# A change to a kernel

A Trainium2 kernel in raw Bass. Each change is traced through the code before it is run; then its result is given, and at the end why.

## The inputs

From the reference program:

~~~python
kernel_name = 'mk_decoder_preln_d1_seqx_r2_042e71'
~~~

The reference program's inputs, by name, type and shape:

~~~text
x: float32 [2, 2048, 512]
ctx_1024: float32 [2, 77, 512]
mask_BxS2_bk0: bool [2, 77]
L0_attn_Wq: float32 [512, 512]
L0_attn_bq: float32 [512]
L0_attn_Wk: float32 [512, 512]
L0_attn_bk: float32 [512]
L0_attn_Wv: float32 [512, 512]
L0_attn_bv: float32 [512]
L0_xattn_Wq: float32 [512, 32]
L0_xattn_bq: float32 [32]
L0_xattn_Wk: float32 [512, 32]
L0_xattn_bk: float32 [32]
L0_xattn_Wv: float32 [512, 32]
L0_xattn_bv: float32 [32]
L0_xattn_Wout: float32 [512, 512]
L0_xattn_bout: float32 [512]
L0_ffn_Wg: float32 [8, 512]
L0_ffn_W1: float32 [8, 512, 2048]
L0_ffn_W2: float32 [8, 1024, 512]
~~~

## The kernel

This version passes the check below. Parts that the changes do not touch are left out, as marked.

~~~python
from contextlib import ExitStack
import concourse.bass as bass
from concourse import mybir
F32 = mybir.dt.float32
F32R = mybir.dt.float32r
BF16 = mybir.dt.bfloat16
U32 = mybir.dt.uint32
I32 = mybir.dt.int32
U8 = mybir.dt.uint8
ALU = mybir.AluOpType
ACT = mybir.ActivationFunctionType
AX = mybir.AxisListType
P = 128
D = 512
KC = D // P
NB, S = 2, 2048
N = NB * S
GT = 512
NG = S // GT
TI = GT // P
H, HD = 8, 64
PAIRS = H // 2
HW = HD + 1
PW = 2 * HW
CK, XH = 77, 32
BR = 33
PADW = 96
EX, TOPK, INNER = 8, 2, 1024
CAP = int(N * TOPK * 1.25 / EX)
ET = CAP // P
FJ = INNER // P
W1P, W2P = FJ, FJ // 2
WP = W1P + W2P
STG = 4
CHUNKS = [4, 4, 2]
QA = NG - 2
JOBS = [2 * TI if g < QA else TI for g in range(NG)]
FIRST = [sum(JOBS[:g]) for g in range(NG)]
JA, JT = sum(JOBS), NG * 2 * TI
JB = JT - JA
POS = TI * PADW
SLOTS = EX * CAP
PHANTOM = CAP
TRASH = SLOTS + PHANTOM
TABLE = TRASH + N * TOPK
LN_EPS, Z_EPS, SIG_EPS = 1e-5, 1e-6, 1e-8
DVE_B, POOL_B = 123, 19
def decoder(nc, x, wq, wk, wv, bq, bk, bv, ctxT, xwqT, xbq, xwk, xbk, xwv4, xbv4, wout, bout,
            mask, wg, w1, w2, out):
    x3d = nc.dram_tensor("x3_rows", (N + P, D), F32, kind="Internal").ap()
    table = nc.dram_tensor("slot_table", (TABLE, 2), U32, kind="Internal").ap()
    base = 16512
    front_at, ffn_at, keep_at = [0], [0], [0]
    def place(name, shape, dt, cursor):
        size = 2 if dt == BF16 else 1 if dt == U8 else 4
        for n in shape[1:]:
            size *= n
        t = nc.alloc_sbuf_tensor_at(name, list(shape), dt, offset=base + cursor[0])
        cursor[0] += (size + 31) // 32 * 32
        return t
    def keep(name, shape, dt=F32):
        return place(name, shape, dt, keep_at)
    ident = keep("ident", [P, P])
    tri = keep("tri", [P, P], BF16)
    onesb = keep("onesb", [P, P], BF16)
    ones = keep("ones", [P, P])
    ones_r = keep("ones_r", [BR, P], F32R)
    bq_c = keep("bq_c", [P, KC])
    bq_neg = keep("bq_neg", [P, KC])
    bk_rows = keep("bk_rows", [BR, D])
    bk_parts = keep("bk_parts", [BR, D], F32R)
    bv_row = keep("bv_row", [1, D])
    ksum_row = keep("ksum_row", [1, D])
    wqk = keep("wqk", [P, KC, NB * PADW])
    wgp = keep("wgp", [P, KC, PADW])
    sbias = keep("sbias", [P, NB, CK])
    maskf = keep("maskf", [P, NB, CK])
    kv = keep("kv", [P, PAIRS, PW])
    half_neg = keep("half_neg", [P, TI])
    half_pos = keep("half_pos", [P, TI])
    iota8 = keep("iota8", [P, EX])
    iota8i = keep("iota8i", [P, EX], I32)
    tok = keep("tok", [P, TI, TOPK])
    toki = keep("toki", [P, TI, TOPK], I32)
    trash = keep("trash", [P, TI, TOPK])
    trashi = keep("trashi", [P, TI, TOPK], I32)
    carry = keep("carry", [P, EX])
    st, mv = ([keep(f"{n}{q}", [P, TI, w]) for q in range(2)] for n, w in (("st", 6), ("mv", 2)))
    var_e, rstd, neg_mean, shift = ([keep(f"{n}{q}", [P, TI]) for q in range(2)]
# ... lines 90 to 126 left out
    def fr(name, shape, dt=F32):
        return place(name, shape, dt, front_at)
    wq_hi, wq_lo, wk_hi, wk_lo = (fr(n, [P, KC, D], F32R) for n in ("wq_hi", "wq_lo", "wk_hi", "wk_lo"))
    x_in = fr("x_in", [P, TI, D])
    xn = fr("xn", [P, TI, D])
# ... lines 132 to 158 left out
    def alias(name, shape, dt, at):
        return place(name, shape, dt, [at])
# ... lines 161 to 170 left out
    wout_sb = place("wout_sb", [P, KC, D], F32, s_at)
# ... lines 172 to 179 left out
    bout_sb = place("bout_sb", [1, D], F32, s_at)
    mask_sb = place("mask_sb", [P, NB * CK], U8, s_at)
    wg_sb = place("wg_sb", [P, KC, EX], F32, s_at)
# ... lines 183 to 186 left out
    def ff(name, shape, dt=F32):
        return place(name, shape, dt, ffn_at)
# ... lines 189 to 202 left out
    with ExitStack() as ctx:
        pg = ctx.enter_context(nc.psum_tensor("pg", [P, 4, 512], F32))
        pt = [ctx.enter_context(nc.psum_tensor(f"pt{i}", [P, 512], F32)) for i in range(2)]
        pj = [ctx.enter_context(nc.psum_tensor(f"pj{i}", [P, 512], F32)) for i in range(2)]
        def sem(name):
            return ctx.enter_context(nc.semaphore(name))
        s_xattn_in = sem("xattn_weights_loaded")
        s_wout_in = sem("wout_mask_wg_loaded")
        s_wk_in = sem("wk_loaded")
        s_wq_in = sem("wq_loaded")
# ... lines 213 to 219 left out
        s_xset = sem("xattn_psum_ready")
        s_xev = sem("xattn_copied")
        s_vpev = sem("vp_copied")
        s_init = sem("dram_initialised")
# ... lines 224 to 258 left out
        s_s = sem("scores_psum_ready")
        s_sev = sem("scores_copied")
        s_s2 = sem("score_stats_ready")
        s_sig = sem("sigma_ready")
# ... lines 263 to 267 left out
        s_lgp = sem("logits_psum_ready")
        s_lgev = sem("logits_copied")
        s_gd = sem("gate_diff_ready")
        s_ge = sem("gate_exp_ready")
        s_hot = sem("onehot_ready")
        s_pos = sem("positions_psum_ready")
        s_posev = sem("positions_copied")
        s_dest = sem("slots_ready")
        s_scat = sem("slots_written")
        s_st = sem("x2_x3_stored")
        s_meta = sem("meta_ready")
        s_wst = [sem(f"w_piece_loaded{i}") for i in range(STG)]
        s_w_hi = sem("w_hi_ready")
        s_w_lo = sem("w_lo_ready")
        s_etab = sem("expert_table_loaded")
        s_etc = sem("expert_table_copied")
        s_xg = sem("rows_gathered")
        s_xet = sem("xe_psum_ready")
        s_xehi = sem("xe_hi_ready")
        s_xelo = sem("xe_lo_ready")
        s_h = sem("h_psum_ready")
        s_gl = sem("gelu_ready")
        s_hp = sem("gelu_gate_ready")
        s_hghi = sem("hg_hi_ready")
        s_hglo = sem("hg_lo_ready")
        s_y = sem("expert_out_psum_ready")
        s_yev = sem("expert_out_scaled")
        s_add = sem("rows_added")
        x_g = x.rearrange("(b g i p) d -> b g p i d", b=NB, g=NG, i=TI, p=P)
        out_g = out[0:N, :].rearrange("(b g i p) d -> b g p i d", b=NB, g=NG, i=TI, p=P)
        x3_g = x3d[0:N, :].rearrange("(b g i p) d -> b g p i d", b=NB, g=NG, i=TI, p=P)
        table_t = table[0:TRASH, :].rearrange("(t p) w -> p t w", p=P)
        XATTN_LOADS, WOUT_LOADS, WK_LOADS, WQ_LOADS, WV_LOADS = 7, 4, 3, 2, 2
        def batch_of(view, b):
            return view[bass.ds(b, 1)].rearrange("o g p i d -> (o g) p i d")
        block = ctx.enter_context(nc.Block())
        def wait(engine, semaphore, value):
            engine.wait_ge(semaphore, value)
        def wait_alone(engine, semaphore, value):
            if not isinstance(value, int):
                engine.to_reg(value)
            engine.wait_ge(s_const, 2)
            engine.wait_ge(semaphore, value)
        @block.sync
        def _(sp):
            xattn = ((ctx_sb[:], ctxT), (xwk_sb[:], xwk), (xwv_sb[:], xwv4), (xbk_sb[:], xbk),
                     (xbv_sb[:], xbv4), (xwqT_sb[:], xwqT), (xbq_sb[:], xbq))
            for dst, src in xattn:
                sp.dma_start(dst, src).then_inc(s_xattn_in, 16)
            sp.dma_start(x_in[:], x_g[0, 0]).then_inc(s_xin, 16)
            for dst, src in ((wk_raw[:], wk.rearrange("(k p) n -> p k n", p=P)),
                             (bk_rows[0:1, :], bk), (bk_rows[BR - 1:BR, :], bk)):
                sp.dma_start(dst, src).then_inc(s_wk_in, 16)
            for dst, src in ((wq_raw[:], wq.rearrange("(k p) n -> p k n", p=P)), (bq_c[:], bq)):
                sp.dma_start(dst, src).then_inc(s_wq_in, 16)
            for dst, src in ((wout_sb[:], wout.rearrange("(k p) n -> p k n", p=P)), (bout_sb[:], bout),
                             (wg_sb[:], wg), (mask_sb[:], mask.partition_broadcast(P))):
                sp.dma_start(dst, src).then_inc(s_wout_in, 16)
            for dst, src in ((wv_sb[:], wv.rearrange("(k p) n -> p k n", p=P)), (bv_row[:], bv)):
                sp.dma_start(dst, src).then_inc(s_wv_in, 16)
            sp.wait_ge(s_const, 1)
            sp.dma_start(table_t, tabinit[:].bitcast(U32)).then_inc(s_init, 16)
            sp.wait_ge(s_vpev, NB)
            sp.wait_ge(s_xev, 3)
            sp.wait_ge(s_init, 16)
            with sp.Fori(0, NB) as b:
                x_b = batch_of(x_g, b)
                out_b, x3_b = batch_of(out_g, b), batch_of(x3_g, b)
                for g in range(1, NG):
                    sp.wait_ge(s_xn, b * NG + g)
                    sp.dma_start(x_in[:], x_b[g]).then_inc(s_xin, 16)
                for g in range(2):
                    sp.dma_start(xr[g][:], x_b[g]).then_inc(s_xr, 16)
                    wait_alone(sp, s_xr, b * 16 * NG + 16 * (g + 1))
                wait_alone(sp, s_xn, b * NG + NG)
                with sp.If(b < NB - 1):
                    sp.dma_start(x_in[:], x_g[NB - 1, 0]).then_inc(s_xin, 16)
                sp.wait_ge(s_kv, b + 1)
                sp.dma_start(xr[2][:], x_b[2]).then_inc(s_xr, 16)
                wait_alone(sp, s_xr, b * 16 * NG + 48)
                for g in range(NG):
                    sp.wait_ge(s_x2t, (b * NG + g + 1) * TI)
                    sp.dma_start(out_b[g], xr[g % 3][:]).then_inc(s_st, 16)
                    sp.wait_ge(s_xn3, (b * NG + g + 1) * TI)
                    sp.dma_start(x3_b[g], xn3[:]).then_inc(s_st, 16)
                    wait_alone(sp, s_st, b * 32 * NG + 32 * (g + 1))
                    if g + 3 < NG:
                        sp.dma_start(xr[g % 3][:], x_b[g + 3]).then_inc(s_xr, 16)
            def piece(e, s):
                if s < W1P:
                    return w1[e, s]
                return w2[e].rearrange("(q f p) n -> q p f n", q=W2P, p=P)[s - W1P]
            def dst(s):
                t = stage[s % STG]
                return t[:] if s < W1P else t[:].rearrange("p (f n) -> p f n", f=2)
            sp.wait_ge(s_kv, NB)
            for s in range(WP):
                if s == W1P:
                    sp.wait_ge(s_scat, 16 + 16 * TI * TOPK * NB * NG)
                    sp.dma_start(etab_next[:], table_t[:, 0:ET]).then_inc(s_etab, 16)
                if s >= STG:
                    sp.wait_ge(s_w_lo, s - STG + 1)
                sp.dma_start(dst(s), piece(0, s)).then_inc(s_wst[s % STG], 16)
            with sp.Fori(1, EX) as e:
                sp.wait_ge(s_etc, e)
                sp.dma_start(etab_next[:], table_t[:, bass.ds(e * ET, ET)]).then_inc(s_etab, 16)
                for s in range(WP):
                    sp.wait_ge(s_w_lo, e * WP + s - STG + 1)
                    if s < W1P:
                        src = w1[bass.ds(e, 1), s].rearrange("o p n -> (o p) n")
                    else:
                        src = w2[bass.ds(e, 1)].rearrange("o (q f p) n -> (o q) p f n",
                                                          q=W2P, p=P)[s - W1P]
                    sp.dma_start(dst(s), src).then_inc(s_wst[s % STG], 16)
            sp.wait_ge(s_etc, EX)
            sp.dma_start(etab_next[:], table_t[:, EX * ET:(EX + 1) * ET]).then_inc(s_etab, 16)
# ... lines 384 to 386 left out
        def _(pool):
            p = nc.gpsimd
            n = [0]
            def step(ins):
                n[0] += 1
                ins.then_inc(s_pself, 1)
                pool.wait_ge(s_pself, n[0])
# ... lines 394 to 404 left out
            p.memset(wqk[:], 0.0)
            p.memset(wgp[:], 0.0)
            p.memset(half_neg[:], -0.5)
            p.memset(half_pos[:], 0.5)
            p.memset(carry[:], 0.0)
            p.memset(zero8[:], 0.0)
            p.memset(metaf[:], 0.0)
            p.iota(iota8i[:], pattern=[[1, EX]], base=0, channel_multiplier=0)
            p.iota(toki[:], pattern=[[P, TI], [0, TOPK]], base=0, channel_multiplier=1)
            p.iota(trashi[:], pattern=[[TOPK * P, TI], [P, TOPK]], base=TRASH,
                   channel_multiplier=1).then_inc(s_const, 1)
            pool.wait_ge(s_const, 1)
            p.dma_start(x3d[N:N + P, :], zrow[:]).then_inc(s_scat, 16)
            p.dma_start(out[N:N + P, :], zrow[:]).then_inc(s_add, 16)
            def first_rstd(b):
                wait_alone(pool, s_stat, b * 2 * NG + 1)
                p.tensor_scalar(var_e[0][:], mv[0][:, :, 1], LN_EPS, None, ALU.add).then_inc(s_pfirst, 1)
                wait_alone(pool, s_pfirst, b + 1)
                p.tensor_tensor(rstd[0][:], var_e[0][:], half_neg[:], ALU.pow).then_inc(s_rstd, 1)
# ... lines 424 to 427 left out
            with pool.Fori(0, NB) as b:
                n[0] = 0
                def link(ins):
                    n[0] += 1
                    ins.then_inc(s_pool, 1)
                    wait_alone(pool, s_pool, b * POOL_B + n[0])
                ns = [0]
                def inverse_std(q):
                    link(p.tensor_scalar(var_e[q][:], mv[q][:, :, 1], LN_EPS, None, ALU.add))
                    return p.tensor_tensor(rstd[q][:], var_e[q][:], half_neg[:], ALU.pow)
                def shift_of(q):
                    return p.tensor_tensor(shift[q][:], neg_mean[q][:], rstd[q][:], ALU.mult)
                def rsqrt_var():
                    ns[0] += 1
                    wait_alone(pool, s_stat, b * 2 * NG + ns[0])
                    inverse_std(0).then_inc(s_rstd, 1)
                def norm2():
                    ns[0] += 1
                    wait_alone(pool, s_stat, b * 2 * NG + ns[0])
                    p.tensor_scalar(neg_mean[0][:], mv[0][:, :, 0], -1.0, None, ALU.mult)
                    link(inverse_std(0))
                    shift_of(0).then_inc(s_rstd, 1)
                def norm3(g):
                    wait_alone(pool, s_stat2, b * NG + g + 1)
                    if g:
                        wait_alone(pool, s_xn3, (b * NG + g) * TI)
                    p.tensor_scalar(neg_mean[1][:], mv[1][:, :, 0], -1.0, None, ALU.mult)
                    link(inverse_std(1))
                    shift_of(1).then_inc(s_rstd2, 1)
                def k_sums(g, tiles):
                    for i in tiles:
                        wait_alone(pool, s_fm, b * JA + FIRST[g] + i + 1)
                        if g == 0 and i == 0:
                            ins = p.tensor_copy(k_sum[:], kf[i % 2][:])
                        else:
                            wait_alone(pool, s_ks, b * NG * TI + g * TI + i)
                            ins = p.tensor_tensor(k_sum[:], k_sum[:], kf[i % 2][:], ALU.add)
                        ins.then_inc(s_ks, 1)
                def late_q(jobs):
                    for s in jobs:
                        wait_alone(pool, s_feat, b * JT + JA + s + 1)
                        p.tensor_tensor(qT[QA + s // KC][:, s % KC, :], fe[s % 2][:], frl[s % 2][:],
                                        ALU.add).then_inc(s_fmq, 1)
                def sigma(g):
                    wait_alone(pool, s_s2, b * NG + g + 1)
                    p.tensor_tensor(sig[:, :, 1], sig[:, :, 0], half_pos[:], ALU.pow).then_inc(s_sig, 1)
                def scatter(g):
                    wait_alone(pool, s_dest, b * NG + g + 1)
                    for c in range(TI * TOPK):
                        p.indirect_dma_start(
                            out=table, out_offset=bass.IndirectOffsetOnAxis(ap=dest[:, c:c + 1], axis=0),
                            in_=pack[:, c, :], in_offset=None).then_inc(s_scat, 16)
                ns[0] = 1
                for g in range(NG):
# ... lines 482 to 505 left out
            def gather(src_tab, t0, tiles):
                for i in range(tiles):
                    p.indirect_dma_start(
                        out=xg[:, i, :], out_offset=None, in_=x3d,
                        in_offset=bass.IndirectOffsetOnAxis(ap=src_tab[:, t0 + i, 0:1], axis=0)
                    ).then_inc(s_xg, 16)
# ... lines 512 to 514 left out
            with pool.Fori(0, EX) as e:
# ... lines 516 to 521 left out
                def ahead(c, tiles, from_next):
                    wait_alone(pool, s_xet, tb + 4 * c + CHUNKS[c])
                    if from_next:
                        wait_alone(pool, s_etab, 16 * (e + 2))
                        gather(etab_next, 0, tiles)
                    else:
                        gather(etab, 4 * (c + 1), tiles)
                def add_rows(c):
                    for i in range(CHUNKS[c]):
                        t = 4 * c + i
                        wait_alone(pool, s_yev, tb + t + 2)
                        wait_alone(pool, s_add, 16 + 16 * (tb + t))
                        p.indirect_dma_start(
                            out=out, out_offset=bass.IndirectOffsetOnAxis(ap=etab[:, t, 0:1], axis=0),
                            in_=ost[i % 2][:], in_offset=None, compute_op=ALU.add).then_inc(s_add, 16)
                with pool.If(count > 4 * P):
                    ahead(0, CHUNKS[1], False)
# ... lines 539 to 551 left out
        def _(act):
# ... lines 553 to 556 left out
            act.wait_ge(s_wk_in, 16 * WK_LOADS)
            a.activation(wk_hi[:], wk_raw[:], ACT.Copy).then_inc(s_whi, 1)
            act.wait_ge(s_bk, 1)
            a.activation(bk_parts[0:1, :], bk_rows[0:1, :], ACT.Copy)
# ... lines 561 to 566 left out
            with act.Fori(0, NB) as b:
                def turned_hi(g):
                    for k in range(KC):
                        act.wait_ge(s_t, b * NG * KC + g * KC + k + 1)
                        a.activation(xT[g][0][:, k, :], pt[k % 2][:], ACT.Copy).then_inc(s_thi, 1)
                def exp_relu(i, bias):
                    a.activation(fe[i][:], pj[i][:], ACT.Exp, bias=bias)
                    a.activation(frl[i][:], pj[i][:], ACT.Relu, bias=bias).then_inc(s_feat, 1)
                def job(g, j):
                    act.wait_ge(s_proj, b * JT + FIRST[g] + j + 1)
                    if g or j >= 2:
                        act.wait_ge(s_fm, b * JA + FIRST[g] + j - 1)
                    exp_relu(j % 2, 0.0 if j < TI else bq_c[:, j - TI:j - TI + 1])
                def late_q(jobs):
                    for s in jobs:
                        act.wait_ge(s_proj, b * JT + JA + s + 1)
                        if s >= 2:
                            act.wait_ge(s_fmq, b * JB + s - 1)
                        i, c = s % 2, slice(s % KC, s % KC + 1)
                        a.activation(fe[i][:], pj[i][:], ACT.Relu, bias=bq_neg[:, c], scale=-1.0
                                     ).then_inc(s_relu, 1)
                        a.activation(frl[i][:], pj[i][:], ACT.Relu, bias=bq_c[:, c])
                        act.wait_ge(s_relu, b * JB + s + 1)
                        a.activation(fe[i][:], fe[i][:], ACT.Exp, scale=-1.0).then_inc(s_feat, 1)
                def khi(g, i):
                    act.wait_ge(s_fm, b * JA + FIRST[g] + i + 1)
                    a.activation(k_hi[:, i, :], kf[i % 2][:], ACT.Copy).then_inc(s_khi, 1)
# ... lines 594 to 607 left out
                act.wait_ge(s_krow, b + 1)
                a.activation(ksum_row[:], pj[0][0:1, :], ACT.Copy).then_inc(s_krev, 1)
                nt = [0]
                BT = (2 * TI + 1) * NG
                def turned(dst):
                    bank = pt[nt[0] % 2]
                    nt[0] += 1
                    act.wait_ge(s_bt, b * BT + nt[0])
                    a.activation(dst, bank[0:dst.shape[0]].rearrange("p (k t) -> p k t", t=P) if len(dst.shape) == 3
                                 else bank[0:dst.shape[0], :], ACT.Copy).then_inc(s_btev, 1)
                def normalise(dst, src, q, done, dstT):
                    for i in range(TI + 1):
                        if i < TI:
                            a.activation(dst[:, i, :], src[:, i, :], ACT.Identity, bias=shift[q][:, i:i + 1],
                                         scale=rstd[q][:, i:i + 1]).then_inc(done, 1)
                        if i >= 1:
                            turned(dstT[:, :, (i - 1) * P:i * P])
# ... lines 625 to 648 left out
            def w_dst(s):
                return (w1_hi[:, s].rearrange("p k n -> p (k n)") if s < W1P else
                        w2_hi[:, 2 * (s - W1P):2 * (s - W1P) + 2].rearrange("p f n -> p (f n)"))
            def split(e, s, final=None):
                act.wait_ge(s_wst[s % STG], e * (16 * WP // STG) + 16 * (s // STG + 1))
                if final is not None:
                    act.wait_ge(s_h, final * FJ + s + 1)
                a.activation(w_dst(s), stage[s % STG][:], ACT.Copy).then_inc(s_w_hi, 1)
            def evac_x(first, tiles):
                for i in tiles:
                    act.wait_ge(s_xet, first + i + 1)
                    a.activation(xe_hi[:, :, i * P:(i + 1) * P],
                                 pt[i % 2][:].rearrange("p (k t) -> p k t", k=KC), ACT.Copy).then_inc(s_xehi, 1)
# ... lines 662 to 716 left out
        def _(pe):
            def three(o, lh, ll, rh, rl, start, stop):
                nc.tensor.matmul(o, lh, rh, start=start, stop=False)
                nc.tensor.matmul(o, lh, rl, start=False, stop=False)
                return nc.tensor.matmul(o, ll, rh, start=False, stop=stop)
# ... lines 722 to 729 left out
            ins.then_inc(s_xset, 1)
            pe.wait_ge(s_xev, 1)
            for m in range(KC):
                mm(pt[m // 3][:, m % 3 * NB * CK:(m % 3 + 1) * NB * CK], xwqT_sb[:, m * P:(m + 1) * P], kT[:],
                   start=True, stop=True)
            mm(pt[1][:, NB * CK:2 * NB * CK], bq_b[:], kT[:], start=True, stop=True).then_inc(s_xset, 1)
            pe.wait_ge(s_wout_in, 16 * WOUT_LOADS)
            for b in range(NB):
                for r in range(KC):
                    mm(pg[0:CK, b, :], vT[:, b * CK:(b + 1) * CK], wout_sb[:, r, :], start=r == 0, stop=False)
                mm(pg[0:CK, b, :], ones[0:1, 0:CK], bout_sb[:], start=False, stop=True).then_inc(s_xset, 1)
            pe.wait_ge(s_xev, 3)
            pe.wait_ge(s_vpev, NB)
            pe.wait_ge(s_wlo, 3)
            pe.wait_ge(s_whi, 3)
            with pe.Fori(0, NB) as b:
                def turn(g, chunks):
                    pe.wait_ge(s_xn, b * NG + g + 1)
                    for k in chunks:
                        if g or k >= 2:
                            pe.wait_ge(s_tlo, b * NG * KC + g * KC + k - 1)
                        for i in range(TI):
                            ins = nc.tensor.transpose(pt[k % 2][:, i * P:(i + 1) * P],
                                                      xn[:, i, k * P:(k + 1) * P], ident[:])
                        ins.then_inc(s_t, 1)
                def q_job(o, m, x_hi, x_lo):
                    for k in range(KC):
                        ins = three(o, wq_hi[:, k, m], wq_lo[:, k, m], x_hi[:, k, :], x_lo[:, k, :],
                                    k == 0, k == KC - 1)
                    ins.then_inc(s_proj, 1)
                def project(g):
                    x_hi, x_lo = xT[g]
                    for j in range(JOBS[g]):
                        if j == 0:
                            pe.wait_ge(s_tlo, b * NG * KC + (g + 1) * KC)
                        if g or j >= 2:
                            pe.wait_ge(s_feat, b * JT + FIRST[g] + j - 1)
                        o = pj[j % 2][:]
                        if j < TI:
                            tk = slice(j * P, (j + 1) * P)
                            mm(o, ones_r[:], bk_parts[:], start=True, stop=False)
                            for k in range(KC):
                                ins = three(o, x_hi[:, k, tk], x_lo[:, k, tk], wk_hi[:, k, :], wk_lo[:, k, :],
                                            False, k == KC - 1)
                            ins.then_inc(s_proj, 1)
                        else:
                            q_job(o, slice((j - TI) * P, (j - TI + 1) * P), x_hi, x_lo)
                def late_q(jobs):
                    for s in jobs:
                        if s >= 2:
                            pe.wait_ge(s_feat, b * JT + JA + s - 1)
                        q_job(pj[s % 2][:], slice(s % KC * P, (s % KC + 1) * P), *xT[QA + s // KC])
                def gram(g, tiles):
                    pe.wait_ge(s_xnlo, b * NG + g + 1)
                    for i in tiles:
                        pe.wait_ge(s_klo, b * NG * TI + g * TI + i + 1)
                        for c in range(KC):
                            m = slice(c * P, (c + 1) * P)
                            ins = three(pg[:, c, :], xn_hi[:, i, m], xn_lo[:, i, m], k_hi[:, i, :], k_lo[:, i, :],
                                        g == 0 and i == 0, g == NG - 1 and i == TI - 1)
                    return ins
# ... lines 791 to 801 left out
                pe.wait_ge(s_feat, b * JT + JA)
                mm(pj[0][0:1, :], ones[:, 0:1], k_sum[:], start=True, stop=True).then_inc(s_krow, 1)
                pe.wait_ge(s_krev, b + 1)
                for m in range(KC):
                    mm(pj[1][:, m:m + 1], ksum_row[0:1, m * P:(m + 1) * P], ones[0:1, 0:1], start=True, stop=True)
                pe.wait_ge(s_gev, b + 1)
                pe.wait_ge(s_wv_in, 16 * WV_LOADS)
                for m in range(KC):
                    cols = slice(m * P, (m + 1) * P)
                    for c in range(KC):
                        mm(pt[0][:, cols], gT[:, c, cols], wv_sb[:, c, cols], start=c == 0, stop=False)
                    ins = mm(pt[0][:, cols], ksum_row[0:1, cols], bv_row[0:1, cols], start=False, stop=True)
                ins.then_inc(s_kv, 1)
                def attend(g, tiles):
                    if g >= QA:
                        pe.wait_ge(s_fmq, b * JB + (g - QA + 1) * KC)
                    if g >= 2 and tiles[0] == 0:
                        pe.wait_ge(s_x2t, (b * NG + g - 1) * TI)
                    for i in tiles:
                        n = b * NG * TI + g * TI + i
                        if g or i >= 2:
                            pe.wait_ge(s_oev, n - 1)
                        for q in range(PAIRS):
                            ins = mm(pg[:, 2 * (i % 2) + q // 2, (q % 2) * PW:(q % 2 + 1) * PW],
                                     qT[g][:, q, i * P:(i + 1) * P], kv[:, q, :], start=True, stop=True)
                        ins.then_inc(s_o, 1)
                nt = [0]
                BT = (2 * TI + 1) * NG
                def bank():
                    if nt[0] >= 2:
                        pe.wait_ge(s_btev, b * BT + nt[0] - 1)
                    nt[0] += 1
                    return pt[(nt[0] - 1) % 2]
                def turn_and_multiply(src, done, turned, g, out, w, ready):
                    for i in range(TI + 1):
                        if i < TI:
                            pe.wait_ge(done, (b * NG + g) * TI + i + 1)
                            to = bank()
                            for k in range(KC):
                                ins = nc.tensor.transpose(to[:, k * P:(k + 1) * P], src[:, i, k * P:(k + 1) * P],
                                                          ident[:])
                            ins.then_inc(s_bt, 1)
                        if i >= 1:
                            pe.wait_ge(s_btev, b * BT + nt[0] - (1 if i < TI else 0))
                            for k in range(KC):
                                ins = mm(out[:, (i - 1) * PADW:i * PADW], turned[:, k, (i - 1) * P:i * P], w(k),
                                         start=k == 0, stop=k == KC - 1)
                    ins.then_inc(ready, 1)
                def scores(g):
                    if g < 2:
                        pe.wait_ge(s_feat, b * JT + (JT if g else JA + 3))
                    if g:
                        pe.wait_ge(s_sev, b * NG + g)
                    if g >= 3:
                        pe.wait_ge(s_posev, b * NG + g - 2)
                    turn_and_multiply(xn2, s_xn2, xT2, g, pj[0],
                                      lambda k: wqk[:, k, bass.ds(b * PADW, PADW)], s_s)
                def logits(g):
                    if g:
                        pe.wait_ge(s_lgev, b * NG + g)
                    turn_and_multiply(xn3, s_xn3, xT3, g, pj[1], lambda k: wgp[:, k, :], s_lgp)
                def turn_exp(g):
                    pe.wait_ge(s_e, b * NG + g + 1)
                    to = bank()
                    for i in range(TI):
                        ins = nc.tensor.transpose(to[0:CK, i * P:(i + 1) * P], sc[:, i, :], ident[:])
                    ins.then_inc(s_bt, 1)
                def values(g):
                    pe.wait_ge(s_btev, b * BT + nt[0])
                    pe.wait_ge(s_oev, (b * NG + min(g + 2, NG)) * TI)
                    for i in range(TI):
                        mm(pg[:, i, :], sT[:, i * P:(i + 1) * P], vp[:, bass.ds(b * D, D)],
                           start=True, stop=True).then_inc(s_x2p, 1)
                def positions(g):
                    pe.wait_ge(s_hot, b * NG + g + 1)
                    if g:
                        pe.wait_ge(s_posev, b * NG + g)
                    pe.wait_ge(s_sev, b * NG + min(g + 3, NG))
                    for i in range(TI):
                        for q in range(i + 1):
                            mm(pj[0][:, POS + i * EX:POS + (i + 1) * EX], (tri if q == i else onesb)[:],
                               hot[:, q, :], start=q == 0, stop=q == i)
                    for q in range(TI):
                        ins = mm(pj[0][:, POS + TI * EX:POS + (TI + 1) * EX], onesb[:], hot[:, q, :],
                                 start=q == 0, stop=q == TI - 1)
                    ins.then_inc(s_pos, 1)
                pe.wait_ge(s_kvev, b + 1)
                attend(0, range(2))
                late_q(range(1))
                attend(0, range(2, TI))
                late_q(range(1, 3))
                for g in range(NG + 2):
                    if g == NG:
                        positions(g - 2)
                    if 1 <= g <= NG:
                        values(g - 1)
                    if g < NG:
                        scores(g)
                    if g >= 2 and g != NG:
                        positions(g - 2)
                    if 1 <= g <= NG:
                        logits(g - 1)
                    if g + 1 < NG:
                        attend(g + 1, range(2))
                    if g == 0:
                        pe.wait_ge(s_sev, b * NG + 1)
                        late_q(range(3, JB - 2))
                    if g < NG:
                        turn_exp(g)
                    if g == 0:
                        late_q(range(JB - 2, JB - 1))
                    if g + 1 < NG:
                        attend(g + 1, range(2, TI))
                    if g == 0:
                        late_q(range(JB - 1, JB))
                assert nt[0] == BT
            pe.wait_ge(s_meta, 1)
            def turn_rows(first, tiles, total):
                pe.wait_ge(s_xg, 16 * (first + total))
                for i in tiles:
                    if i >= 2:
                        pe.wait_ge(s_xelo, first + i - 1)
                    for k in range(KC):
                        ins = nc.tensor.transpose(pt[i % 2][:, k * P:(k + 1) * P], xg[:, i, k * P:(k + 1) * P],
                                                  ident[:])
                    ins.then_inc(s_xet, 1)
            turn_rows(0, range(CHUNKS[0]), CHUNKS[0])
            with pe.Fori(0, EX) as e:
                count = pe.value_load(meta[0:1, 0, bass.ds(e, 1)], min_val=0, max_val=CAP)
                tb = pe.value_load(meta[0:1, 1, bass.ds(e, 1)], min_val=0, max_val=EX * ET)
                ib = pe.value_load(meta[0:1, 2, bass.ds(e, 1)], min_val=0, max_val=EX * 3)
                def up(c, tiles):
                    w = tiles * P
                    pe.wait_ge(s_xelo, tb + 4 * c + CHUNKS[c])
                    for j in range(FJ):
                        if c == 0:
                            pe.wait_ge(s_w_lo, e * WP + j + 1)
                        if j >= 2:
                            pe.wait_ge(s_hp, (ib + c) * FJ + j - 1)
                        for half in range(2):
                            m = slice(half * P, (half + 1) * P)
                            for k in range(KC):
                                ins = three(pg[:, 2 * half + j % 2, 0:w], w1_hi[:, j, k, m], w1_lo[:, j, k, m],
                                            xe_hi[:, k, 0:w], xe_lo[:, k, 0:w], k == 0, k == KC - 1)
                        ins.then_inc(s_h, 1)
                def down(c, tiles, ahead):
# ... lines 948 to 951 left out
                    for i in range(CHUNKS[c]):
                        m = slice(i * P, (i + 1) * P)
                        pe.wait_ge(s_yev, tb + 4 * c + max(i, 1))
                        if i < tiles:
                            for j in range(FJ):
                                if i == 0:
                                    pe.wait_ge(s_hglo, (ib + c) * FJ + j + 2)
                                ins = three(pj[i % 2][:], hg_hi[:, j, m], hg_lo[:, j, m], w2_hi[:, j, :],
                                            w2_lo[:, j, :], j == 0, j == FJ - 1)
                        else:
                            ins = mm(pj[i % 2][:], w1_hi[:, 0, 0, 0:P], w2_hi[:, 0, :], start=True, stop=True)
                        ins.then_inc(s_y, 1)
                        if i == 0 and ahead > 2:
                            turn_rows(following, range(2, ahead), ahead)
                def chunk(c, tiles, ahead):
                    up(c, tiles)
                    down(c, tiles, ahead)
                def last_chunk(c):
                    with pe.If(count > (4 * c + 3) * P):
                        chunk(c, 4, CHUNKS[0])
                    with pe.Else():
                        with pe.If(count > (4 * c + 2) * P):
                            chunk(c, 3, CHUNKS[0])
                        with pe.Else():
                            chunk(c, 2, CHUNKS[0])
# ... lines 977 to 983 left out
                with pe.Else():
                    last_chunk(0)
        @block.vector
        def _(dve):
            v = nc.vector
            n = [0]
            def step(ins):
                n[0] += 1
                ins.then_inc(s_dself, 1)
                dve.wait_ge(s_dself, n[0])
            def low(dst, src, hi):
                return v.tensor_tensor(dst, src, hi.bitcast(F32), ALU.subtract)
            def first_stats(b):
                dve.wait_ge(s_xin, 16 * (b * NG + 1))
                for i in range(TI):
                    ins = v.bn_stats(st[0][:, i, :], x_in[:, i, :])
                ins.then_inc(s_first, 1)
                wait_alone(dve, s_first, b + 1)
                for i in range(TI):
                    ins = v.bn_aggr(mv[0][:, i, :], st[0][:, i, :])
                ins.then_inc(s_stat, 1)
            def normalise(b, g):
                dve.wait_ge(s_rstd, b * 2 * NG + g + 1)
                for i in range(TI):
                    ins = v.tensor_scalar(xn[:, i, :], x_in[:, i, :], mv[0][:, i, 0:1], rstd[0][:, i:i + 1],
                                          ALU.subtract, ALU.mult)
                ins.then_inc(s_xn, 1)
            dve.wait_ge(s_xattn_in, 16 * XATTN_LOADS)
            v.tensor_copy(bq_b[:], xbq_sb[:].broadcast_to([XH, P]))
            dve.wait_ge(s_xset, 1)
            v.tensor_scalar(kT[:], pj[0][0:XH, 0:NB * CK], xbk_sb[:], float(D) ** -0.5, ALU.add, ALU.mult)
            v.tensor_scalar(vT[:], pj[1][:, 0:NB * CK], xbv_sb[:], None, ALU.add).then_inc(s_xev, 1)
            first_stats(0)
            dve.wait_ge(s_const, 2)
            dve.wait_ge(s_xset, 2)
            for m in range(KC):
                v.tensor_copy(wqk[:, m, :].rearrange("p (b c) -> p b c", b=NB)[:, :, 0:CK],
                              pt[m // 3][:, m % 3 * NB * CK:(m % 3 + 1) * NB * CK]
                              .rearrange("p (b c) -> p b c", b=NB))
            v.tensor_copy(sbias[:], pt[1][:, NB * CK:2 * NB * CK].rearrange("p (b c) -> p b c", b=NB)
                          ).then_inc(s_xev, 1)
            normalise(0, 0)
            dve.wait_ge(s_whi, 1)
            low(wk_lo[:], wk_raw[:], wk_hi[:]).then_inc(s_wlo, 1)
            dve.wait_ge(s_whi, 2)
            low(bk_parts[BR - 1:BR, :], bk_rows[BR - 1:BR, :], bk_parts[BR - 1:BR, :]).then_inc(s_wlo, 1)
            dve.wait_ge(s_wq_in, 16 * WQ_LOADS)
            v.tensor_scalar(bq_neg[:], bq_c[:], -1.0, None, ALU.mult)
            dve.wait_ge(s_whi, 3)
            low(wq_lo[:], wq_raw[:], wq_hi[:]).then_inc(s_wlo, 1)
            dve.wait_ge(s_wout_in, 16 * WOUT_LOADS)
            v.tensor_scalar(maskf[:].rearrange("p b c -> p (b c)"), mask_sb[:], -1e-32, None, ALU.mult)
            v.tensor_copy(iota8[:], iota8i[:]).then_inc(s_hglo, 1)
            v.tensor_copy(tok[:], toki[:])
            v.tensor_copy(trash[:], trashi[:])
            v.tensor_copy(wgp[:, :, 0:EX], wg_sb[:]).then_inc(s_xev, 1)
            dve.wait_ge(s_xev, 3)
            with dve.Fori(0, NB) as b:
                n[0] = 0
                def link(ins, alone=False):
                    n[0] += 1
                    ins.then_inc(s_dve, 1)
                    (wait_alone if alone else wait)(dve, s_dve, b * DVE_B + n[0])
                def aggregate(q=0):
                    for i in range(TI):
                        ins = v.bn_aggr(mv[q][:, i, :], st[q][:, i, :])
                    ins.then_inc(s_stat2 if q else s_stat, 1)
                def stats_in(g, tiles):
                    if tiles[0] == 0:
                        dve.wait_ge(s_xin, 16 * (b * NG + g + 1))
                    for i in tiles:
                        ins = v.bn_stats(st[0][:, i, :], x_in[:, i, :])
                    return ins
                def turned_lo(g):
                    for k in range(KC):
                        dve.wait_ge(s_thi, b * NG * KC + g * KC + k + 1)
                        low(xT[g][1][:, k, :], pt[k % 2][:], xT[g][0][:, k, :]).then_inc(s_tlo, 1)
                def job(g, j):
                    dve.wait_ge(s_feat, b * JT + FIRST[g] + j + 1)
                    if j < TI:
                        if g or j >= 2:
                            dve.wait_ge(s_ks, b * NG * TI + g * TI + j - 1)
                            dve.wait_ge(s_klo, b * NG * TI + g * TI + j - 1)
                        dst = kf[j % 2][:]
                    else:
                        dst = qT[g][:, j - TI, :]
                    v.scalar_tensor_tensor(dst, fe[j % 2][:], 1.0, frl[j % 2][:], ALU.min, ALU.add
                                           ).then_inc(s_fm, 1)
                for g in range(NG):
                    turned_lo(g)
                    dve.wait_ge(s_xnhi, b * NG + g + 1)
                    low(xn_lo[:], xn[:], xn_hi[:]).then_inc(s_xnlo, 1)
                    for j in range(max(JOBS[g], TI + 1)):
                        if j < JOBS[g]:
                            job(g, j)
                        if 1 <= j <= TI:
                            dve.wait_ge(s_khi, b * NG * TI + g * TI + j)
                            dve.wait_ge(s_fm, b * JA + FIRST[g] + j)
                            low(k_lo[:, j - 1, :], kf[(j - 1) % 2][:], k_hi[:, j - 1, :]).then_inc(s_klo, 1)
                        if g + 1 < NG:
                            if j == 0:
                                stats_in(g + 1, range(2))
                            if j == 1:
                                link(stats_in(g + 1, range(2, TI)), True)
                                aggregate()
                            if j == 3:
# ... lines 1090 to 1097 left out
                v.tensor_copy(kv[HD:P, :, HW:HW + HD], kvp[HD:P, :, HD:P])
                v.tensor_copy(kv[0:HD, :, HD], pj[1][0:HD, 0:PAIRS])
                v.tensor_copy(kv[HD:P, :, HW + HD], pj[1][HD:P, 0:PAIRS]).then_inc(s_kvev, 1)
                def attention_out(g):
                    x1 = xr[g % 3]
                    dve.wait_ge(s_xr, 16 * (b * NG + g + 1))
                    for pair in range(TI // 2):
                        for q in range(2):
                            dve.wait_ge(s_o, b * NG * TI + g * TI + 2 * pair + q + 1)
                            ins = v.tensor_scalar(den[:, q], pg[:, 2 * q:2 * q + 2, HD:HD + 3 * HW + 1:HW],
                                                  Z_EPS, None, ALU.add)
                        link(ins)
                        for q in range(2):
                            ins = v.reciprocal(zz[:, q], den[:, q])
                        link(ins)
                        for q in range(2):
                            v.tensor_tensor(
                                kf[q][:].rearrange("p (a h c) -> p a h c", a=2, h=4),
                                pg[:, 2 * q:2 * q + 2, 0:4 * HW].rearrange("p a (h w) -> p a h w", w=HW)[:, :, :, 0:HD],
                                zz[:, q].unsqueeze(3).broadcast_to([P, 2, 4, HD]), ALU.mult).then_inc(s_oev, 1)
                        dve.wait_ge(s_oev, b * NG * TI + g * TI + 2 * pair + 2)
                        for q in range(2):
# ... lines 1120 to 1122 left out
                        for q in range(2):
                            ins = v.bn_stats(st[0][:, 2 * pair + q, :], x1[:, 2 * pair + q, :])
                    link(ins, True)
                    aggregate()
                def score_stats(g):
                    dve.wait_ge(s_s, b * NG + g + 1)
                    v.tensor_tensor(sc[:], pj[0][:, 0:POS].rearrange("p (i c) -> p i c", c=PADW)[:, :, 0:CK],
                                    sbias[:, bass.ds(b, 1), :].broadcast_to([P, TI, CK]), ALU.add).then_inc(s_sev, 1)
                    dve.wait_ge(s_sev, b * NG + g + 1)
                    for i in range(TI):
                        ins = v.bn_stats(st2[:, i, :], sc[:, i, :])
                    link(ins, True)
                    for i in range(TI):
                        ins = v.bn_aggr(mv2[:, i, :], st2[:, i, :])
                    link(ins)
                    v.tensor_scalar(sig[:, :, 0], mv2[:, :, 1], CK / (CK - 1.0), None, ALU.mult).then_inc(s_s2, 1)
                def softmax(g):
                    dve.wait_ge(s_sig, b * NG + g + 1)
                    link(v.tensor_scalar(sig[:, :, 2], sig[:, :, 1], SIG_EPS, None, ALU.add))
                    link(v.reciprocal(sig[:, :, 3], sig[:, :, 2]))
                    for i in range(TI):
                        ins = v.tensor_scalar(sc[:, i, :], sc[:, i, :], mv2[:, i, 0:1], sig[:, i, 3:4],
                                              ALU.subtract, ALU.mult)
                    link(ins)
                    link(v.tensor_tensor(sc[:], sc[:], maskf[:, bass.ds(b, 1), :].broadcast_to([P, TI, CK]), ALU.add))
                    link(v.tensor_reduce(smax[:], sc[:], AX.X, ALU.max))
                    v.tensor_tensor(sc[:], sc[:], smax[:].unsqueeze(2).broadcast_to([P, TI, CK]),
                                    ALU.subtract).then_inc(s_ex, 1)
                def cross_out(g):
                    x2 = xr[g % 3]
                    for i in range(TI + 1):
                        m = b * NG * TI + g * TI + i
                        if i < TI:
                            dve.wait_ge(s_x2p, m + 1)
                            v.scalar_tensor_tensor(x2[:, i, :], pg[:, i, :], sinv[:, i:i + 1], x2[:, i, :],
                                                   ALU.mult, ALU.add).then_inc(s_x2t, 1)
                        if i >= 1:
                            dve.wait_ge(s_x2t, m)
# ... lines 1161 to 1163 left out
                def sums(g):
                    dve.wait_ge(s_e, b * NG + g + 1)
                    link(v.tensor_reduce(ssum[:], sc[:], AX.X, ALU.add))
                    link(v.reciprocal(sinv[:], ssum[:]))
                def route(g):
                    dve.wait_ge(s_lgp, b * NG + g + 1)
                    v.tensor_copy(lg[:], pj[1][:, 0:TI * PADW].rearrange("p (i c) -> p i c", c=PADW)[:, :, 0:EX]
                                  ).then_inc(s_lgev, 1)
                    wait_alone(dve, s_lgev, b * NG + g + 1)
                    for i in range(TI):
                        ins = v.max(top[:, i, :], lg[:, i, :])
# ... lines 1175 to 1184 left out
                def gates(g):
                    dve.wait_ge(s_ge, b * NG + g + 1)
                    link(v.tensor_scalar(gs[:], ge[:], 1.0, None, ALU.add))
                    link(v.reciprocal(gate[:, :, 0], gs[:]))
                    link(v.tensor_tensor(gate[:, :, 1], ge[:], gate[:, :, 0], ALU.mult))
                def place_tokens(g):
# ... lines 1191 to 1193 left out
                    v.tensor_tensor(carry[:], pj[0][:, POS + TI * EX:POS + (TI + 1) * EX], carry[:],
                                    ALU.add).then_inc(s_posev, 1)
                    link(v.tensor_tensor(ohp[:], oh[:], pos[:].unsqueeze(2).broadcast_to([P, TI, TOPK, EX]), ALU.mult))
                    link(v.tensor_reduce(pe_[:], ohp[:], AX.X, ALU.add))
# ... lines 1198 to 1246 left out
            def w_parts(s):
                if s < W1P:
                    return [t[:, s].rearrange("p k n -> p (k n)") for t in (w1_lo, w1_hi)]
                return [t[:, 2 * (s - W1P):2 * (s - W1P) + 2].rearrange("p f n -> p (f n)") for t in (w2_lo, w2_hi)]
            def split(e, s):
                dve.wait_ge(s_w_hi, e * WP + s + 1)
                lo, hi = w_parts(s)
                low(lo, stage[s % STG][:], hi).then_inc(s_w_lo, 1)
            def evac_x(first, tiles):
                for i in range(tiles):
                    dve.wait_ge(s_xehi, first + i + 1)
                    low(xe_lo[:, :, i * P:(i + 1) * P], pt[i % 2][:].rearrange("p (k t) -> p k t", k=KC),
                        xe_hi[:, :, i * P:(i + 1) * P]).then_inc(s_xelo, 1)
# ... lines 1260 to 1262 left out
            with dve.Fori(0, EX) as e:
# ... lines 1264 to 1266 left out
                def jobs(c):
                    w = CHUNKS[c] * P
                    for j in range(FJ + 1):
                        if j < FJ:
                            dve.wait_ge(s_gl, (ib + c) * FJ + j + 1)
                            dve.wait_ge(s_hglo, (ib + c) * FJ + max(j, 1))
                            v.tensor_tensor(hp[j % 2][:, 0:w], gl[j % 2][:, 0:w], pg[:, 2 + j % 2, 0:w],
                                            ALU.mult).then_inc(s_hp, 1)
                        if j >= 1:
                            dve.wait_ge(s_hghi, (ib + c) * FJ + j)
                            dve.wait_ge(s_hp, (ib + c) * FJ + j)
                            low(hg_lo[:, j - 1, 0:w], hp[(j - 1) % 2][:, 0:w],
                                hg_hi[:, j - 1, 0:w]).then_inc(s_hglo, 1)
                        if c == 0 and 2 <= j < 2 + W2P:
                            split(e, W1P + j - 2)
# ... lines 1282 to 1296 left out
def kernel(x, ctx_1024, mask_BxS2_bk0, L0_attn_Wq, L0_attn_bq, L0_attn_Wk, L0_attn_bk, L0_attn_Wv,
# ... lines 1298 to 1302 left out
    def a(t):
        return np.asarray(t)
    arrays = {
# ... lines 1306 to 1311 left out
        "xwv4": np.tile(a(L0_xattn_Wv), (1, P // XH)).reshape(KC, P, P).transpose(1, 0, 2),
        "xbv4": np.tile(a(L0_xattn_bv), P // XH).reshape(P, 1),
# ... lines 1314 to 1321 left out
    for name, value in arrays.items():
        arrays[name] = value = np.ascontiguousarray(value)
        args[name] = nc.dram_tensor(name, value.shape, mybir.dt.from_np(value.dtype), kind="ExternalInput").ap()
    args["out"] = nc.dram_tensor("out_rows", (N + P, D), F32, kind="ExternalOutput").ap()
# ... lines 1326 to 1329 left out
~~~

## The check

Each version is built for the chip and then run in the instruction-level simulator with its race detector on. The run must end, and the outputs must be finite and agree with the reference within bounds. A version can fail by a data race, a semaphore race, a deadlock, NaN or inf, wrong values, a read of memory that it has not written, or a refusal by the build. The simulator fills memory that was never written with NaN and refuses most reads of bytes that still belong to an earlier tile. The race detector takes semaphore waits and drains, with what follows from them, as order. Queue order serves between TensorE's matmuls and transposes, except in the row-tile case below; on another engine it does not order a compute instruction's write after an earlier compute instruction's read, whatever the distance. It also counts as data races, when nothing orders them, two engines on one PSUM bank and 32-partition quadrant, reads included; two matmuls from different row tiles of one tiling mode into one bank and quadrant; and two Pool instructions in which different Q7 cores both read or both write the same 16 partitions, the cores being counted from each operand's start partition. A wait on an engine's compute instruction covers its earlier compute instructions. Most reads of SBUF or PSUM bytes last written under another tensor's name are refused, padding included.

## Change 1, to the kernel above

~~~diff
--- before.py
+++ after.py
@@ -44,6 +44,7 @@
 TRASH = SLOTS + PHANTOM
 TABLE = TRASH + N * TOPK
 LN_EPS, Z_EPS, SIG_EPS = 1e-5, 1e-6, 1e-8
+WARM_VALUES, WARM_LAST = 12, 34
 DVE_B, POOL_B = 123, 19
 def decoder(nc, x, wq, wk, wv, bq, bk, bv, ctxT, xwqT, xbq, xwk, xbk, xwv4, xbv4, wout, bout,
             mask, wg, w1, w2, out):
@@ -315,14 +316,14 @@
             for dst, src in xattn:
                 sp.dma_start(dst, src).then_inc(s_xattn_in, 16)
             sp.dma_start(x_in[:], x_g[0, 0]).then_inc(s_xin, 16)
+            for dst, src in ((wout_sb[:], wout.rearrange("(k p) n -> p k n", p=P)), (bout_sb[:], bout),
+                             (wg_sb[:], wg), (mask_sb[:], mask.partition_broadcast(P))):
+                sp.dma_start(dst, src).then_inc(s_wout_in, 16)
             for dst, src in ((wk_raw[:], wk.rearrange("(k p) n -> p k n", p=P)),
                              (bk_rows[0:1, :], bk), (bk_rows[BR - 1:BR, :], bk)):
                 sp.dma_start(dst, src).then_inc(s_wk_in, 16)
             for dst, src in ((wq_raw[:], wq.rearrange("(k p) n -> p k n", p=P)), (bq_c[:], bq)):
                 sp.dma_start(dst, src).then_inc(s_wq_in, 16)
-            for dst, src in ((wout_sb[:], wout.rearrange("(k p) n -> p k n", p=P)), (bout_sb[:], bout),
-                             (wg_sb[:], wg), (mask_sb[:], mask.partition_broadcast(P))):
-                sp.dma_start(dst, src).then_inc(s_wout_in, 16)
             for dst, src in ((wv_sb[:], wv.rearrange("(k p) n -> p k n", p=P)), (bv_row[:], bv)):
                 sp.dma_start(dst, src).then_inc(s_wv_in, 16)
             sp.wait_ge(s_const, 1)
@@ -885,12 +886,20 @@
                         ins = mm(pj[0][:, POS + TI * EX:POS + (TI + 1) * EX], onesb[:], hot[:, q, :],
                                  start=q == 0, stop=q == TI - 1)
                     ins.then_inc(s_pos, 1)
+                def keep_warm(to, products):
+                    for _ in range(products):
+                        mm(to[:, 0:POS], wk_hi[:, 0, 0:P], wk_hi[:, 0, 0:POS], start=True, stop=True)
                 pe.wait_ge(s_kvev, b + 1)
                 attend(0, range(2))
                 late_q(range(1))
                 attend(0, range(2, TI))
                 late_q(range(1, 3))
                 for g in range(NG + 2):
+                    if 2 <= g <= NG:
+                        pe.wait_ge(s_sev, b * NG + g)
+                        if g >= 3:
+                            pe.wait_ge(s_posev, b * NG + g - 2)
+                        keep_warm(pj[0], WARM_VALUES)
                     if g == NG:
                         positions(g - 2)
                     if 1 <= g <= NG:
@@ -899,6 +908,9 @@
                         scores(g)
                     if g >= 2 and g != NG:
                         positions(g - 2)
+                    if g == NG:
+                        pe.wait_ge(s_lgev, b * NG + g - 1)
+                        keep_warm(pj[1], WARM_LAST)
                     if 1 <= g <= NG:
                         logits(g - 1)
                     if g + 1 < NG:
@@ -1023,6 +1035,12 @@
             v.tensor_copy(sbias[:], pt[1][:, NB * CK:2 * NB * CK].rearrange("p (b c) -> p b c", b=NB)
                           ).then_inc(s_xev, 1)
             normalise(0, 0)
+            dve.wait_ge(s_wout_in, 16 * WOUT_LOADS)
+            v.tensor_scalar(maskf[:].rearrange("p b c -> p (b c)"), mask_sb[:], -1e-32, None, ALU.mult)
+            v.tensor_copy(iota8[:], iota8i[:]).then_inc(s_hglo, 1)
+            v.tensor_copy(tok[:], toki[:])
+            v.tensor_copy(trash[:], trashi[:])
+            v.tensor_copy(wgp[:, :, 0:EX], wg_sb[:]).then_inc(s_xev, 1)
             dve.wait_ge(s_whi, 1)
             low(wk_lo[:], wk_raw[:], wk_hi[:]).then_inc(s_wlo, 1)
             dve.wait_ge(s_whi, 2)
@@ -1031,12 +1049,6 @@
             v.tensor_scalar(bq_neg[:], bq_c[:], -1.0, None, ALU.mult)
             dve.wait_ge(s_whi, 3)
             low(wq_lo[:], wq_raw[:], wq_hi[:]).then_inc(s_wlo, 1)
-            dve.wait_ge(s_wout_in, 16 * WOUT_LOADS)
-            v.tensor_scalar(maskf[:].rearrange("p b c -> p (b c)"), mask_sb[:], -1e-32, None, ALU.mult)
-            v.tensor_copy(iota8[:], iota8i[:]).then_inc(s_hglo, 1)
-            v.tensor_copy(tok[:], toki[:])
-            v.tensor_copy(trash[:], trashi[:])
-            v.tensor_copy(wgp[:, :, 0:EX], wg_sb[:]).then_inc(s_xev, 1)
             dve.wait_ge(s_xev, 3)
             with dve.Fori(0, NB) as b:
                 n[0] = 0
~~~

### Trace

1. The hunks.
- Constants `WARM_VALUES, WARM_LAST = 12, 34`.
- SP: the four `s_wout_in` loads move ahead of the wk and wq loads.
- PE: `keep_warm` adds matmuls reading `wk_hi` and writing columns 0:384 of a bank. Twelve go to `pj[0]` at g = 2, 3, 4, behind `s_sev` and `s_posev`. Thirty-four go to `pj[1]` at g = 4, behind `s_lgev`.
- DVE: the block maskf, iota8, tok, trash, wgp, with its `s_hglo` and third `s_xev` increments, moves ahead of the wk_lo, bk_parts, bq_neg and wq_lo work.

2. SP order. In both versions no wait separates the three load groups, so their destinations had to be disjoint already. Each group has its own semaphore and full count (64, 48, 32). The swap only changes timing.

3. Inputs of the moved block. `dve.wait_ge(s_const, 2)` stands before both positions, so the Pool iotas and the wgp memset are covered. `s_wout_in` reaches 64 without needing DVE. `s_xev` still counts vT, sbias, wgp, in that order. PE and DVE waits for 3 still cover wgp, maskf, iota8, tok and trash.

4. What did `s_xev >= 3` cover that it no longer does? It used to follow `low(wq_lo[:], wq_raw[:], wq_hi[:])`; now it precedes every raw-weight subtraction. Waiters shown are SP, PE and DVE.
- PE also has `pe.wait_ge(s_wlo, 3)` and `s_whi, 3`, so the low parts are ready.
- SP may refill bytes shared with wk_raw or wq_raw. Its first loop DMA goes to `x_in`, which was loaded beside the raw weights and so is disjoint. Before `xr[0]` it passes `s_xn >= 1, 2, 3`; the second comes from the DVE loop, after wq_lo's subtraction in DVE order. That covers the DVE reads, and through the `s_whi` waits the ACT reads.
- DVE's own loop writes: queue order alone would not cover a write after a read. `turned_lo(0)` first waits `s_thi >= 1`, fed by ACT after `s_t`, fed by PE after `s_wlo >= 3`. The chain includes wq_lo's and bq_neg's instructions.
- ACT's xT write waits on the same `s_t`. Its `xn_hi` write and lines 561 to 566 are left out.

5. Operands of `keep_warm`. `wk_hi[:, 0, 0:P]` and `wk_hi[:, 0, 0:POS]` are F32R, 128 rows, 384 moving columns, one bank of fp32 output: under the 512 limit. `project` already uses wk_hi as a matmul operand. wk_hi is written once before the loop and needed at b = 1, so b = 0 cannot overlay it.

6. `pj[0]` contents and readers. NG = 4.
- g = 2: scores(0), (1) issued; `s_sev >= 4b+2` shows both copied. No positions of this batch exist, and DVE's earlier reads from the previous batch are covered by that wait. ACT's late_q reads were closed by `s_feat` 32b+32 in scores(1).
- g = 3: scores 0..2 and positions(0) issued; waits are 4b+3 and 4b+1.
- g = 4: scores 0..3, positions 0 and 1; waits 4b+4 and 4b+2.
No pending result or DVE read remains in the bank. Later groups open with `start=True`, so cleared bits do no harm.

7. `pj[1]` at g = 4. logits(0..2) are issued, and `s_lgev >= 4b+3` is the very wait logits(3) makes next. DVE's copy out is over.

8. Can the earlier waits deadlock? `s_sev` for group g-1 precedes its softmax, which values(g-1) needs through turn_exp. At g = 4 the `s_posev` wait already stood in positions(2), before values(3). At g = 3, `s_posev >= 4b+1` used to stand in scores(3), after values(2); now it precedes values(2). If DVE ran cross_out(2) before place_tokens(0), this would hang. The DVE schedule is left out. The old code at g = 4 required place_tokens(1) before cross_out(3); a regular schedule puts place_tokens(0) before cross_out(2) likewise.

9. Does the FFN phase overwrite wk_hi under the last 34 matmuls at b = 1? `sp.wait_ge(s_kv, NB)` no longer covers wk_hi's last read. SP reaches it only after `s_xn3 >= 32`. In ACT's `normalise`, tile 3's increment follows `turned` for tile 1, which waits `s_bt` from logits(3)'s transposes, issued by PE after the warm matmuls. So the stage loads are ordered behind them. ACT's w1_hi writes follow its own later `turned` waits, and DVE's follow `s_w_hi`. Pool's first gather setup is left out, but scatter(3) depends on positions(3), later on PE.

10. Forecast: the shown lines close every new access. The riskiest is the late wk_hi read against FFN reuse, closed by `act.wait_ge(s_bt, b * BT + nt[0])` ahead of the last s_xn3 increment. The residual risk is the unseen DVE order at g = 3, and ACT's xn_hi write. A pass is expected.

Verdict before the run: it passes the check (chance of passing: 82 in 100).

### Result

The version passed the check.

## Why change 1 passed

A near version failed with a data race:

~~~text
PsumBankConflict: PSUM bank conflict (core 0): PE WRITE(pj0) and the earlier Activation READ(pj0) both use PSUM bank 6, partitions 0-31, and nothing orders them: the earlier instruction is Activation instruction #125 and engine PE is only synchronized with Activation instructions through #122.
Prior Instruction I-1862 : ACT Activation out=[dt.float32@frl0_141_set:[[512, 128], [1, 512]]] in=[dt.float32@pj0_set:[[512, 128], [1, 512]], dt.float32@bq_c_54_set+2:[[4, 128], [1, 1]], 1, 0] func=ActivationFunctionType.Relu 
[cut]
~~~

From that version to this one:

~~~diff
--- before.py
+++ after.py
@@ -45,5 +45,5 @@
 TABLE = TRASH + N * TOPK
 LN_EPS, Z_EPS, SIG_EPS = 1e-5, 1e-6, 1e-8
-WARM_VALUES, WARM_LAST = 14, 36
+WARM_VALUES, WARM_LAST = 12, 34
 DVE_B, POOL_B = 123, 19
 def decoder(nc, x, wq, wk, wv, bq, bk, bv, ctxT, xwqT, xbq, xwk, xbk, xwv4, xbv4, wout, bout,
@@ -896,5 +896,5 @@
                 late_q(range(1, 3))
                 for g in range(NG + 2):
-                    if 1 <= g <= NG:
+                    if 2 <= g <= NG:
                         pe.wait_ge(s_sev, b * NG + g)
                         if g >= 3:
~~~

The place where it could most easily have broken is the first `keep_warm(pj[0], WARM_VALUES)` of a batch. The late q projections also use `pj[0]`: with JB = 8, job s = 6 is issued by `late_q(range(JB - 2, JB - 1))` at g = 0, and ACT reads it with two Relu instructions. The wait in job 7 is for `s_feat` 32b+30, which covers only jobs up to 5. The wait that covers jobs 6 and 7 is in `scores(1)`: `pe.wait_ge(s_feat, b * JT + (JT if g else JA + 3))`, that is 32b+32.

With `if 2 <= g <= NG:`, the first warm matmul comes after `scores(1)` in PE order. In the near version, `if 1 <= g <= NG:` put it ahead of `scores(1)`, behind `s_sev` 4b+1 alone, which is DVE's count and does not cover that ACT read. The message names an ACT Relu from `pj0` into `frl0` with `bq_c_54_set+2`. That is column 2, so job 6 (6 % KC = 2).

The rule comes from the check's text and the message: two engines on one bank and quadrant need an order. The Trainium skill's PSUM page says the same of the chip, with reads included. The counts 14 and 36 against 12 and 34 change no order.

The trace in hindsight. The forecast was right. Step 6 decided it: at g = 2 "ACT's late_q reads were closed by `s_feat` 32b+32 in scores(1)", which is exactly the order the near version lacked. Step 8 left the DVE schedule as a guess; the pass settles that the earlier `s_posev` wait at g = 3 does not hang in the simulator. The `xn_hi` write in step 4 and the Pool gather setup in step 9 rested on left-out lines; the detector reported nothing there.

To carry over. When filler matmuls are added to a shared PSUM bank, list every engine that read the bank's last contents and find, before the filler in PE order, the wait on each of them. A wait that stands in the next real user of the bank comes too late for a filler placed ahead of it.
